# A change to a kernel

A Trainium2 kernel in raw Bass. Each change is traced through the code before it is run; then its result is given, and at the end why.

## The inputs

From the reference program:

~~~python
kernel_name = 'mk_flamingo_gated_d4_seqx_r4_675da3'
~~~

The reference program's inputs, by name, type and shape:

~~~text
x: float32 [8, 112, 512]
ctx_2048: float32 [8, 375, 512]
itok_BxS_0_1023: int32 [8, 112]
mask_BxSx4224_bf0: bool [8, 112, 1056]
g_xattn: float32 [4]
g_ffn: float32 [4]
L0_xattn_W_kvc: float32 [512, 128]
L0_xattn_W_dq: float32 [512, 192]
L0_xattn_W_uq: float32 [192, 2048]
L0_xattn_W_qr: float32 [192, 1024]
L0_xattn_W_uk: float32 [128, 2048]
L0_xattn_W_kr: float32 [128, 64]
L0_xattn_W_uv: float32 [128, 2048]
L0_xattn_W_o: float32 [2048, 512]
L0_ffn_wa: float32 [512, 16]
L0_ffn_rg: float32 [16, 512, 256]
L0_ffn_rgb: float32 [16, 256]
L0_ffn_rw1: float32 [16, 512, 256]
L0_ffn_rb1: float32 [16, 256]
L0_ffn_rw2: float32 [16, 256, 512]
L0_ffn_rb2: float32 [16, 512]
L0_ffn_sg: float32 [2, 512, 256]
L0_ffn_sgb: float32 [2, 256]
L0_ffn_sw1: float32 [2, 512, 256]
L0_ffn_sb1: float32 [2, 256]
L0_ffn_sw2: float32 [2, 256, 512]
L0_ffn_sb2: float32 [2, 512]
L1_xattn_Wq: float32 [512, 512]
L1_xattn_bq: float32 [512]
L1_xattn_Wk: float32 [512, 512]
L1_xattn_bk: float32 [512]
L1_xattn_Wv: float32 [512, 512]
L1_xattn_bv: float32 [512]
L1_xattn_Wo: float32 [512, 512]
L1_xattn_bo: float32 [512]
L1_ffn_gate_w: float32 [16, 512]
L1_ffn_w_gate: float32 [16, 512, 352]
L1_ffn_w_up: float32 [16, 512, 352]
L1_ffn_w_down: float32 [16, 352, 512]
L1_ffn_sw_gate: float32 [512, 704]
L1_ffn_sw_up: float32 [512, 704]
L1_ffn_sw_down: float32 [704, 512]
L2_xattn_decay: float32 []
L2_xattn_W_in: float32 [512, 512]
L2_xattn_b_in: float32 [512]
L2_xattn_W_out: float32 [512, 512]
L2_xattn_b_out: float32 [512]
L2_xattn_gamma: float32 [512]
L2_xattn_beta: float32 [512]
L2_ffn_gate_w: float32 [16, 512]
L2_ffn_w13: float32 [16, 704, 512]
L2_ffn_w2: float32 [16, 512, 352]
L2_ffn_sw13: float32 [1408, 512]
L2_ffn_sw2: float32 [512, 704]
L3_xattn_wq: float32 [512, 512]
L3_xattn_wk: float32 [512, 512]
L3_xattn_wv: float32 [512, 512]
L3_xattn_wo: float32 [512, 512]
L3_ffn_w1: float32 [1365, 512]
L3_ffn_w3: float32 [1365, 512]
L3_ffn_w2: float32 [512, 1365]
~~~

## The kernel

This version passes the check below. Parts that the changes do not touch are left out, as marked.

~~~python
from contextlib import ExitStack
import numpy as np
import concourse.bass as bass
from concourse import mybir
F32 = mybir.dt.float32
F32R = mybir.dt.float32r
I32 = mybir.dt.int32
U32 = mybir.dt.uint32
ALU = mybir.AluOpType
ACT = mybir.ActivationFunctionType
AX_X = mybir.AxisListType.X
B, TOK, D = 8, 112, 512
NT = B * TOK
HALF = NT // 2
KD = D // 128
T = 375
KT, TT = 3, 125
NEG = -1e30
LN_EPS = 1e-5
H, HD, KVC, QC, R = 16, 128, 128, 192, 64
# ... lines 21 to 28 left out
E = 16
CAP = 256
BLK = 128
def most_blocks(top_k):
    return (E + (NT * top_k - top_k) // BLK + 1) // 2 * 2
MAX_BLOCKS = most_blocks(6)
CLEARS = 2
# ... lines 36 to 38 left out
class Chip:
    def __init__(self, nc, ctx):
        self.nc = nc
        self.used = []
        def sb(name, shape, dt=F32):
            return ctx.enter_context(nc.sbuf_tensor(name, shape, dt))
# ... lines 45 to 48 left out
        self.ident = sb("ident", [128, 128])
        self.ones = sb("ones", [128, 128])
        self.before = sb("before", [TOK, TOK])
        self.tanh_g = sb("tanh_g", [128, 8])
        self.raw_g = sb("raw_g", [128, 8])
        self.eps = sb("eps", [128, 1])
# ... lines 55 to 61 stand in the diff
        self.table = sb("table", [1, 3 * MAX_BLOCKS + E + 1], I32)
        self.block_ids = sb("block_ids", [TOK, MAX_BLOCKS])
        self.thresholds = sb("thresholds", [TOK, 7])
        self.turns = sb("turns", [TOK, E])
# ... lines 66 to 73 stand in the diff
        self.ctx_loaded = nc.alloc_semaphore("ctx_loaded")
# ... lines 75 to 81 stand in the diff
        self.mv = sb("mv", [TOK, B, 2])
        self.sd = sb("sd", [TOK, B])
        self.rstd = sb("rstd", [TOK, B])
        self.context_life = ExitStack()
        self.ctxT = self.context_life.enter_context(nc.sbuf_tensor("ctxT", [128, KD, B * T], F32))
    def sems(self, stage, *names):
        own = [self.nc.alloc_semaphore(f"{stage}_{n}") for n in names]
        self.used += own
        return own
    def clear_semaphores(self):
        self.nc.clear_and_free_semaphores(self.used)
        self.used = []
        self.nc.all_engine_barrier()
# ... lines 95 to 100 stand in the diff
            sp.dma_start(s.x[:, :, :], d["x"].rearrange("b p d -> p b d")).then_inc(loaded, 16)
            sp.dma_start(s.raw_g[:, 0:4], d["g_xattn"].partition_broadcast(128)).then_inc(loaded, 16)
            sp.dma_start(s.raw_g[:, 4:8], d["g_ffn"].partition_broadcast(128)).then_inc(loaded, 16)
            if beside:
# ... lines 105 to 112 left out
        @block.gpsimd
        def _(pool):
            pool.memset(s.ident[:, :], 0.0).then_inc(made, 1)
# ... lines 116 to 128 stand in the diff
            pool.wait_ge(masked, 4)
            pool.tensor_copy(s.expert_ids[:, :], s.key_ids[:, 0:E])
            pool.tensor_copy(s.token_ids[:, :], s.ids_i[:, :])
# ... lines 132 to 148 stand in the diff
    with ExitStack() as ctx:
        stats_done, mv_done, sd_done, rstd_done, norm_done, tr_done = s.sems(
            name, "stats_done", "mv_done", "sd_done", "rstd_done", "norm_done", "tr_done")
        copied = s.sems(name, "copied")[0]
        block = ctx.enter_context(nc.Block())
# ... lines 154 to 158 left out
        def _(dve):
            for n in range(B + 4):
# ... lines 161 to 170 left out
                if n >= 4:
                    b = n - 4
                    dve.wait_ge(rstd_done, b + 1)
                    dve.tensor_scalar(s.xn[:, b, :], s.x[:, b, :], s.mv[:, b, 0:1], s.rstd[:, b:b + 1],
                                      ALU.subtract, ALU.mult).then_inc(norm_done, 1)
# ... lines 176 to 206 left out
def router_stage(nc, s, name, top_k, layer, softmax, eps, shared, ring, capacity=None):
    NB = most_blocks(top_k)
    width, func, biases = shared.width, shared.func, shared.biases
    chunks = chunks_of(width)
    FC = len(chunks)
    PIECES = 2 * FC
# ... lines 213 to 228 stand in the diff
            gates = sb("gates", [TOK, E + 2, B])
            gT = sb("gT", [E + 2, B * TOK])
        lmax = sb("lmax", [TOK, B])
# ... lines 232 to 238 left out
        top_i = sb("top_i", [TOK, B, 8], U32)
# ... lines 240 to 242 left out
        hot = sb("hot", [TOK, top_k, B, E])
        part = sb("part", [TOK, B, E])
        mix = sb("mix", [TOK, B, E]) if biases else None
        chosen = sb("chosen", [TOK, B, E])
# ... lines 247 to 253 stand in the diff
        blocks = sb("blocks", [TOK, E])
        upto = sb("upto", [TOK, E])
# ... lines 256 to 262 stand in the diff
        pairs = sb("pairs", [1, NB // 2])
        pair_count = sb("pair_count", [1, 1])
        logits = logits_of(s)
# ... lines 266 to 268 left out
        block = ctx.enter_context(nc.Block())
        @block.sync
        def _(sp):
            sp.dma_start(s.xn_rows.rearrange("(b p) d -> p b d", p=TOK), s.xn[:, :, :]).then_inc(rows_stored, 16)
            if biases:
                sp.dma_start(bg[:, :], biases[0][:, E, :]).then_inc(extra, 16)
                sp.dma_start(bu[:, :], biases[1][:, E, :]).then_inc(extra, 16)
                sp.dma_start(bd[:, :], biases[2]).then_inc(extra, 16)
# ... lines 277 to 295 stand in the diff
                half, (f0, fn) = q // FC, chunks[q % FC]
                if q >= 2:
                    pe.wait_ge(h_done, q - 1)
                for weight, out, done in ((wg, s.bank[2 * (q % 2)], g_done), (wu, s.bank[2 * (q % 2) + 1], u_done)):
# ... lines 300 to 305 left out
            def ranks_and_counts():
                pe.wait_ge(hot_done, 1)
# ... lines 308 to 310 left out
                pe.matmul(ranks, s.before[:, :], chosen[:, :, :].rearrange("p b e -> p (b e)"),
                          start=False, stop=True).then_inc(rank_done, 1)
            pe.wait_ge(shared.loaded[0], 16 * 4)
# ... lines 314 to 317 left out
            if biases:
                pe.wait_ge(gates_ready, 1)
                for b in range(B):
                    mm = pe.transpose(s.bank[6 + b // 4][0:E + 2, (b % 4) * TOK:(b % 4 + 1) * TOK], gates[:, :, b],
                                      s.ident[0:TOK, 0:TOK])
                mm.then_inc(gT_done, 1)
            for q in range(4, PIECES):
                gate_up(q)
            pe.wait_ge(ranks_read, 1)
# ... lines 327 to 333 stand in the diff
                    pe.wait_ge(y_added, b - 3)
                if biases:
                    pe.matmul(out, gT[:, b * TOK:(b + 1) * TOK], bd[:, :], start=True, stop=False)
                for c, (f0, fn) in enumerate(chunks):
# ... lines 338 to 346 stand in the diff
                act.wait_ge(step, 3)
                act.activation(expd[:, :, :], shifted[:, :, :], ACT.Exp).then_inc(exp_done, 1)
            else:
                act.activation(expd[:, :, :], logits, ACT.Exp, scale=-1.0).then_inc(exp_done, 1)
            if biases:
                act.wait_ge(extra, 48)
            for q in range(PIECES):
                f0, fn = chunks[q % FC]
                act.wait_ge(g_done, q + 1)
                if q >= 2:
                    act.wait_ge(h_done, q - 1)
                kind = dict(bias=bg[0:fn, q % FC:q % FC + 1]) if biases else {}
                act.activation(acted[0:fn, q % 2, :], s.bank[2 * (q % 2)][0:fn, 0:HALF], func, **kind).then_inc(act_done, 1)
            if biases:
                act.wait_ge(gT_done, 1)
# ... lines 362 to 365 left out
        def _(dve):
            chain = [0]
            def then(instruction):
                chain[0] += 1
                instruction.then_inc(step, 1)
                dve.wait_ge(step, chain[0])
# ... lines 372 to 375 left out
            def hidden(q):
                half, c, (f0, fn) = q // FC, q % FC, chunks[q % FC]
                dve.wait_ge(u_done, q + 1)
                dve.wait_ge(act_done, q + 1)
                out = hT[0:fn, c, half * HALF:(half + 1) * HALF]
                up = s.bank[2 * (q % 2) + 1][0:fn, 0:HALF]
                if biases:
                    dve.scalar_tensor_tensor(out=out, in0=up, scalar=bu[0:fn, c:c + 1], in1=acted[0:fn, q % 2, :],
                                             op0=ALU.add, op1=ALU.mult).then_inc(h_done, 1)
                else:
                    dve.tensor_tensor(out, up, acted[0:fn, q % 2, :], ALU.mult).then_inc(h_done, 1)
            then(dve.memset(running[:, 0, :], 0.0))
            if softmax:
                then(dve.tensor_reduce(lmax[:, :], logits, AX_X, ALU.max))
                then(dve.tensor_tensor(shifted[:, :, :], logits, over(lmax[:, :]), ALU.subtract))
                dve.wait_ge(exp_done, 1)
# ... lines 392 to 394 left out
            else:
                dve.wait_ge(exp_done, 1)
# ... lines 397 to 413 left out
            dve.sem_inc(hot_done, 1)
# ... lines 415 to 420 left out
            if biases:
                dve.wait_ge(extra, 48)
            hidden(0)
            if biases:
# ... lines 425 to 429 left out
                dve.tensor_copy(gates[:, 0:E, :].rearrange("p e b -> p b e"), mix[:, :, :]).then_inc(gates_ready, 1)
            then(dve.tensor_scalar(top[:, :, 0:top_k], top[:, :, 0:top_k], s.tanh_g[0:TOK, 4 + layer:5 + layer], None,
                                   ALU.mult))
            dve.wait_ge(rank_done, 1)
            if capacity:
                then(dve.tensor_scalar(kept[:, :, :], rank, float(capacity), None, ALU.is_lt))
                then(dve.tensor_scalar(counts[:, :], counted, float(capacity), None, ALU.min))
                then(dve.tensor_scalar(place[:, :, :], rank, float(capacity - 1), None, ALU.min))
# ... lines 438 to 440 left out
            dve.sem_inc(ranks_read, 1)
            then(dve.tensor_tensor(over_t[:, :, :], counts[:, :].unsqueeze(2).to_broadcast([TOK, E, 7]),
                                   s.thresholds[:, :].unsqueeze(1).to_broadcast([TOK, E, 7]), ALU.is_gt))
            then(dve.tensor_reduce(blocks[:, :], over_t[:, :, :], AX_X, ALU.add))
            then(dve.tensor_tensor_scan(upto[:, :], s.ones[0:TOK, 0:E], blocks[:, :], 0.0, ALU.mult, ALU.add))
            then(dve.tensor_tensor(first[:, :], upto[:, :], blocks[:, :], ALU.subtract))
            then(dve.tensor_scalar(first_slot[:, :], first[:, :], float(BLK), None, ALU.mult))
# ... lines 448 to 472 stand in the diff
            then(dve.tensor_scalar(s.table[0:1, MAX_BLOCKS:MAX_BLOCKS + NB], field[:, :], 1.0, None, ALU.add))
            then(dve.tensor_tensor(field[:, :], expert[:, :], parity[:, :], ALU.add))
            then(dve.tensor_scalar(field[:, :], field[:, :], -1.0, load_inc(layer) / 2, ALU.add, ALU.mult))
            then(dve.tensor_scalar(s.table[0:1, 2 * MAX_BLOCKS:2 * MAX_BLOCKS + NB], field[:, :], 1.0, None, ALU.add))
            then(dve.memset(s.table[0:1, 3 * MAX_BLOCKS:3 * MAX_BLOCKS + 2], 0))
            then(dve.tensor_copy(s.table[0:1, 3 * MAX_BLOCKS + 2:3 * MAX_BLOCKS + E], first[0:1, 1:E - 1]))
            then(dve.tensor_tensor(pairs[:, :], upto[0:1, E - 1:E].to_broadcast([1, NB // 2]), s.twos[0:1, 0:NB // 2],
# ... lines 480 to 511 stand in the diff
        load_gate_up(sp, self.dram, e, self.wg[:, v, :, :], self.wu[:, v, :, :], self.w_loaded[v])
    def load_biases(self, sp, e, v):
        rows = self.biases[bass.ds(e, 1)].rearrange("o i f -> o (i f)").to_broadcast([BLK, 2 * self.width])
        sp.dma_start(self.bias_rows[:, v, :, :].rearrange("p i f -> p (i f)"), rows).then_inc(self.w_loaded[v], 16)
    def load_down(self, sp, e, v):
        load_down(sp, self.dram, e, self.width, self.wd[:, v, :, :], self.d_loaded[v])
        if self.biases is not None:
            sp.sem_inc(self.d_loaded[v], 16)
    def load_first(self, sp):
        for v in range(2):
            sp.sem_inc(self.w_loaded[v], 1)
            sp.sem_inc(self.d_loaded[v], 1)
# ... lines 524 to 527 left out
class Shared:
    def __init__(self, nc, ctx, s, name, w_gate, w_up, w_down, width, func, biases=None):
        self.name, self.dram, self.width, self.func, self.biases = name, (w_gate, w_up, w_down), width, func, biases
        FC = len(chunks_of(width))
        self.w = [[ctx.enter_context(nc.sbuf_tensor(f"{name}_shared_{n}{i}", shape, F32))
                   for n, shape in (("g", [128, KD, width]), ("u", [128, KD, width]), ("d", [128, FC, D]))] for i in range(2)]
        self.loaded = s.sems(name, "shared0", "shared1")
        self.stored = s.sems(name, "stored0", "stored1")
# ... lines 536 to 553 left out
def pairs_less_one(eng, s, top_k):
    at = 3 * MAX_BLOCKS + E
    return eng.value_load(s.table[0:1, at:at + 1], min_val=1, max_val=most_blocks(top_k) // 2 - 1)
def combine_stage(nc, s, name, shared, layer, top_k):
    width, func, biases = shared.width, shared.func, shared.biases
    chunks = chunks_of(width)
    FC = len(chunks)
    PIECES = 2 * FC
    DEPTH = 4
    with ExitStack() as ctx:
        def sb(n, shape, dt=F32):
            return ctx.enter_context(nc.sbuf_tensor(f"{name}_{n}", shape, dt))
        g_done, u_done, act_done, h_done, y_done, y_added, extra, combined, outputs_stored = s.sems(
            name, "g_done", "u_done", "act_done", "h_done", "y_done", "y_added", "extra", "combined", "outputs_stored")
        spare = sb("spare", [128, 1])
        gathered = s.sems(name, *[f"gathered{j}" for j in range(DEPTH)])
# ... lines 570 to 574 left out
        rows = sb("rows", [TOK, DEPTH, D])
        block = ctx.enter_context(nc.Block())
        @block.sync
        def _(sp):
            if biases:
                sp.dma_start(bg[:, :], biases[0][:, E + 1, :]).then_inc(extra, 16)
# ... lines 581 to 592 left out
        def _(pe):
# ... lines 594 to 603 left out
            for b in range(B):
                pe.wait_ge(h_done, FC * (1 + b // (B // 2)))
                if b >= 4:
                    pe.wait_ge(y_added, b - 3)
# ... lines 608 to 612 left out
        def _(act):
            pairs = pairs_less_one(act, s, top_k)
            for v in range(2):
                act.wait_ge(shared.stored[v], pairs * 16 + 17)
            act.copy(spare[:, :], s.ones[:, 0:1]).then_inc(outputs_stored, 1)
            if biases:
                act.wait_ge(extra, 32)
            for q in range(PIECES):
                f0, fn = chunks[q % FC]
                act.wait_ge(g_done, q + 1)
                if q >= 2:
                    act.wait_ge(h_done, q - 1)
                kind = dict(bias=bg[0:fn, q % FC:q % FC + 1]) if biases else {}
                act.activation(acted[0:fn, q % 2, :], s.bank[2 * (q % 2)][0:fn, 0:HALF], func, **kind).then_inc(act_done, 1)
        @block.vector
        def _(dve):
            added = [0]
            def combine_some(upto, own=0):
                if own:
                    dve.wait_ge(y_added, own)
# ... lines 633 to 641 left out
            if biases:
                dve.wait_ge(extra, 32)
            for q in range(PIECES):
                half, c, (f0, fn) = q // FC, q % FC, chunks[q % FC]
                dve.wait_ge(u_done, q + 1)
                dve.wait_ge(act_done, q + 1)
                out = hT[0:fn, c, half * HALF:(half + 1) * HALF]
                up = s.bank[2 * (q % 2) + 1][0:fn, 0:HALF]
                if biases:
                    dve.scalar_tensor_tensor(out=out, in0=up, scalar=bu[0:fn, c:c + 1], in1=acted[0:fn, q % 2, :],
                                             op0=ALU.add, op1=ALU.mult).then_inc(h_done, 1)
                else:
                    dve.tensor_tensor(out, up, acted[0:fn, q % 2, :], ALU.mult).then_inc(h_done, 1)
                combine_some(5 * (q + 1))
            rest = top_k * B - added[0]
            for b in range(B):
                dve.wait_ge(y_done, b + 1)
                dve.wait_ge(combined, added[0])
                dve.scalar_tensor_tensor(out=s.x[:, b, :], in0=s.bank[4 + b % 4][0:TOK, :],
                                         scalar=s.tanh_g[0:TOK, 4 + layer:5 + layer], in1=s.x[:, b, :],
                                         op0=ALU.mult, op1=ALU.add).then_inc(y_added, 1)
                combine_some(top_k * B - rest + (b + 1) * rest // B, own=b + 1)
def routed_blocks_stage(nc, s, name, layer, top_k, ring, shared, width, func):
    chunks = chunks_of(width)
    FC = len(chunks)
# ... lines 667 to 682 stand in the diff
        if bias_rows is not None:
            biased_g, biased_u = sb("biased_g", [BLK, 2, width]), sb("biased_u", [BLK, 2, width])
        hT = sb("hT", [128, 2, FC, BLK])
        y = sb("y", [BLK, 2, D])
        bank_g, bank_u, bank_x, bank_h, bank_y = s.bank[0:2], s.bank[2:4], s.bank[4], s.bank[5], s.bank[6:8]
        block = ctx.enter_context(nc.Block())
        def over_blocks(eng, first, step, last):
            pairs = pairs_less_one(eng, s, top_k)
            first()
            with eng.Fori(0, pairs) as i:
                step(i * 2 + 1, 1, i)
# ... lines 694 to 696 left out
        def _(sp):
            with sp.Fori(1, E // 2) as i:
                for v in range(2):
                    free_at = sp.value_load(s.table[0:1, bass.ds(i * 2 + (3 * MAX_BLOCKS + v), 1)], min_val=0,
                                            max_val=MAX_BLOCKS)
                    sp.wait_ge(u_done, free_at + 2)
                    ring.load_gate_up(sp, i * 2 + v, v)
                    if bias_rows is not None:
                        sp.wait_ge(h_done, free_at + 2)
                        ring.load_biases(sp, i * 2 + v, v)
                    sp.wait_ge(y_done, free_at + 2)
                    ring.load_down(sp, i * 2 + v, v)
        @block.gpsimd
# ... lines 710 to 721 stand in the diff
        @block.tensor
        def _(pe):
            pe.sem_inc(tx_done, 2)
            pe.sem_inc(u_done, 2)
            pe.sem_inc(th_done, 2)
            pe.sem_inc(y_done, 2)
            def turn_x(n, v, m):
                pe.wait_ge(xg_loaded[v], m * 16 + 16)
                pe.wait_ge(xT_copied, n + 1)
                for k in range(KD):
                    mm = pe.transpose(bank_x[:, k * BLK:(k + 1) * BLK], xg[:, v, k * 128:(k + 1) * 128], s.ident[:, :])
                mm.then_inc(tx_done, 1)
# ... lines 734 to 737 left out
            def gate_up(n, v, m, entry):
                at, need = entry
                for w in range(2):
                    pe.wait_ge(w_loaded[w], need[w])
                pe.wait_ge(xT_copied, n + 2)
                pe.wait_ge(h_done, n + 1)
# ... lines 744 to 749 left out
            def turn_h(n, v, m):
                pe.wait_ge(h_done, n + 3)
# ... lines 752 to 755 left out
            def down(n, v, m, entry):
                at, need = entry
                for w in range(2):
                    pe.wait_ge(d_loaded[w], need[w])
# ... lines 760 to 770 left out
            def step(n, v, m):
# ... lines 772 to 785 left out
        def _(act):
            act.sem_inc(xT_copied, 1)
            act.sem_inc(stored[0], 1)
            act.sem_inc(stored[1], 1)
# ... lines 790 to 794 left out
            def hidden(n, v, m):
                act.wait_ge(g_done if bias_rows is None else g_biased, n + 1)
                act.wait_ge(h_done, n + 1)
                gate = bank_g[v][:, 0:width] if bias_rows is None else biased_g[:, v, :]
                act.activation(acted[:, v, :], gate, func).then_inc(act_done, 1)
# ... lines 800 to 806 left out
            def step(n, v, m):
# ... lines 808 to 816 left out
        def _(dve):
# ... lines 818 to 820 left out
            def add_biases(n, v):
                at = dve.value_load(s.table[0:1, bass.ds(n, 1)], min_val=0, max_val=1)
                rows = [bias_rows[:, bass.ds(at, 1), j, :].rearrange("p o f -> p (o f)") for j in range(2)]
# ... lines 824 to 853 left out
            def step(n, v, m):
# ... lines 855 to 863 left out
def routed_ffn(nc, s, d, layer, top_k, width, func, softmax, eps, capacity=None):
# ... lines 865 to 867 left out
    with ExitStack() as own:
        shared = Shared(nc, own, s, f"f{layer}", *dram, width, func, biases)
        with ExitStack() as of_ring:
            gate_loaded = s.sems(f"r{layer}", "gate_loaded")[0]
            ring = Ring(nc, of_ring, s, f"f{layer}r", dram, width, bias_rows)
# ... lines 873 to 880 left out
class DecayedSums:
    def __init__(self, nc, ctx, s):
        def sb(n, shape):
            return ctx.enter_context(nc.sbuf_tensor(f"l2s_{n}", shape, F32))
        self.s = s
        self.loaded, self.exp_done, self.step, self.summed = s.sems("l2s", "loaded", "exp_done", "step", "summed")
# ... lines 887 to 895 left out
    def exponential(self, act):
        act.wait_ge(self.loaded, 16)
        act.activation(self.decay_exp[:, :], self.decay[:, :], ACT.Exp, scale=-1.0).then_inc(self.exp_done, 1)
    def coefficients(self, dve):
        s, chain = self.s, [0]
        def then(instruction):
            chain[0] += 1
            instruction.then_inc(self.step, 1)
            dve.wait_ge(self.step, chain[0])
        then(dve.memset(self.ones[:, :], 1.0))
        dve.wait_ge(self.exp_done, 1)
# ... lines 907 to 920 left out
class ProjectWeights:
    def __init__(self, nc, ctx, s):
        def sb(n, shape, dt=F32):
            return ctx.enter_context(nc.sbuf_tensor(f"l0w_{n}", shape, dt))
        self.loaded = s.sems("l0w", "loaded")[0]
# ... lines 926 to 928 left out
        self.ids = sb("ids", [TOK, B], I32)
        self.sin = sb("sin", [128, T])
    def load(self, sp, d, a):
        for dst, src in ((self.dq[:, :, :], d["l0_w_dq"].rearrange("(k p) n -> p k n", p=128)),
                         (self.kvc[:, :, :], d["l0_w_kvc"].rearrange("(k p) n -> p k n", p=128)),
                         (self.kr[:, :, :], d["l0_w_kr"]), (a.cos[:, :], d["cos"]), (self.sin[:, :], d["sin"]),
                         (self.ids[:, :], d["ids"]), (a.sin_from[:, :], d["sin_from"])):
            sp.dma_start(dst, src).then_inc(self.loaded, 16)
def latent_project_stage(nc, s, d, a, w):
    with ExitStack() as ctx:
        def sb(n, shape, dt=F32):
            return ctx.enter_context(nc.sbuf_tensor(f"l0p_{n}", shape, dt))
        (kv_done, kv_copied, rot_done, rot_mul, rot_added, tr_done, tr_copied, q_done, ids_f) = s.sems(
            "l0p", "kv_done", "kv_copied", "rot_done", "rot_mul", "rot_added", "tr_done",
            "tr_copied", "q_done", "ids_f")
        q_copied = s.sems("l0p", "q_copied")[0]
        masked = a.masked
        w_kvc, w_kr, w_dq, ids_i, loaded = w.kvc, w.kr, w.dq, w.ids, w.loaded
        part = sb("part", [128, 2, 2, T])
        ids = sb("ids", [TOK, B])
        low = sb("low", [TOK, 2, T])
        sums = DecayedSums(nc, ctx, s)
        block = ctx.enter_context(nc.Block())
        @block.sync
        def _(sp):
            sums.load(sp, d)
            a.load_weights(sp, d, 0)
            clear_scratch(sp, s)
        @block.tensor
        def _(pe):
            pe.wait_ge(loaded, 112)
            for q in range(4):
                m, half = q // 2, q % 2
                for k in range(KD):
# ... lines 963 to 966 left out
            for b in range(B + 1):
                if b < B:
                    if b < 2:
                        pe.wait_ge(q_copied, b + 1)
# ... lines 971 to 976 left out
                if b >= 1:
                    c = b - 1
                    pe.wait_ge(kv_copied, c + 1)
                    if c == 0:
                        pe.wait_ge(q_copied, 4)
# ... lines 982 to 993 left out
        def _(act):
            sums.exponential(act)
            for q in range(4):
                act.wait_ge(q_done, q + 1)
                dst = (a.qcT0, a.qcT1)[q // 2]
                act.activation(dst[:, (q % 2) * HALF:(q % 2 + 1) * HALF], s.bank[q][:, 0:HALF], ACT.Copy)\
                   .then_inc(q_copied, 1)
# ... lines 1001 to 1011 left out
        def _(dve):
            sums.coefficients(dve)
            dve.wait_ge(s.ctx_loaded, 16 * KD)
            for b in range(B):
# ... lines 1016 to 1019 left out
                for v, table in enumerate((a.cos, w.sin)):
                    dve.tensor_tensor(part[:, b % 2, v, :], s.bank[2 + 2 * (b % 2) + v][:, 0:T], table[:, :],
                                      ALU.mult).then_inc(rot_mul, 1)
                dve.wait_ge(rot_mul, 2 * (b + 1))
                dve.tensor_tensor(a.krT[:, b * T:(b + 1) * T], part[:, b % 2, 0, :], part[:, b % 2, 1, :],
                                  ALU.add).then_inc(rot_added, 1)
        @block.gpsimd
        def _(pool):
            pool.wait_ge(loaded, 112)
            pool.tensor_copy(ids[:, :], ids_i[:, :]).then_inc(ids_f, 1)
            pool.wait_ge(ids_f, 1)
            for b in range(B):
                pool.tensor_scalar(low[:, 0, :], s.key_ids[:, :], ids[:, b:b + 1], -float(LOOKBACK),
                                  ALU.subtract, ALU.is_ge).then_inc(masked, 1)
                pool.tensor_scalar(low[:, 1, :], s.key_ids[:, :], ids[:, b:b + 1], 0.0,
                                  ALU.subtract, ALU.is_le).then_inc(masked, 1)
                pool.wait_ge(masked, 4 * b + 2)
                pool.tensor_tensor(a.mask[:, b, :], low[:, 0, :], low[:, 1, :], ALU.add).then_inc(masked, 1)
                pool.wait_ge(masked, 4 * b + 3)
                pool.tensor_scalar(a.mask[:, b, :], a.mask[:, b, :], -2.0, -NEG / SCALE0, ALU.add, ALU.mult)\
                    .then_inc(masked, 1)
def latent_attention_stage(nc, s, d, a):
    N = B * GH
    with ExitStack() as ctx:
        def sb(n, shape, dt=F32):
            return ctx.enter_context(nc.sbuf_tensor(f"l0a_{n}", shape, dt))
        (w_done, w_copied, qr_done, qr_mul, qr_added, s_done, s_masked, shift, e_done, inv_done, p_done,
         pt_done, pt_copied, z_done, z_copied, y_done, y_added) = s.sems(
# ... lines 1048 to 1055 left out
        shared = sb("shared", [128, 2 * KT * GH * TOK])
        part = shared[:, 0:4 * HALF].rearrange("p (i v n) -> p i v n", i=2, v=2)
# ... lines 1058 to 1081 left out
        def _(pe):
            pe.sem_inc(qr_done, 1)
# ... lines 1084 to 1215 left out
        def _(dve):
# ... lines 1217 to 1219 left out
            def rotate(g, i):
# ... lines 1221 to 1228 left out
                for q in range(4):
                    to, of = slice(32 * q, 32 * q + 32), slice(32 * (q ^ 1), 32 * (q ^ 1) + 32)
# ... lines 1231 to 1281 left out
class HeadWeights:
    def __init__(self, nc, ctx, s):
        def sb(n, shape):
            return ctx.enter_context(nc.sbuf_tensor(f"l1w_{n}", shape, F32))
# ... lines 1286 to 1298 left out
def heads_attention_stage(nc, s, d, w):
    N = B * GH
    VB = 128
    with ExitStack() as ctx:
        def sb(n, shape, dt=F32):
            return ctx.enter_context(nc.sbuf_tensor(f"l1a_{n}", shape, dt))
# ... lines 1305 to 1502 left out
class Recurrence:
    def __init__(self, nc, ctx, s):
        def sb(n, shape):
            return ctx.enter_context(nc.sbuf_tensor(f"l2a_{n}", shape, F32))
# ... lines 1507 to 1522 left out
def recurrence_stage(nc, s, r):
    with ExitStack() as ctx:
        def sb(n, shape):
            return ctx.enter_context(nc.sbuf_tensor(f"l2r_{n}", shape, F32))
# ... lines 1527 to 1533 left out
        rows = sb("rows", [B, D])
# ... lines 1535 to 1611 left out
def cache_attention_stage(nc, s, d, w, t):
    with ExitStack() as ctx:
        def sb(n, shape, dt=F32):
            return ctx.enter_context(nc.sbuf_tensor(f"l3a_{n}", shape, dt))
# ... lines 1616 to 1652 left out
        def _(pe):
# ... lines 1654 to 1680 left out
            def turn(b):
# ... lines 1682 to 1684 left out
                for t in range(KT + 1):
                    rows = TT if t < KT else TOK
# ... lines 1687 to 1802 left out
def ternary_ffn_stage(nc, s, d, t):
# ... lines 1804 to 1807 left out
    PIECES = 2 * L3_CHUNKS
    with ExitStack() as ctx:
        def sb(n, shape, dt=F32):
            return ctx.enter_context(nc.sbuf_tensor(f"f3_{n}", shape, dt))
        below_done, tern_done, xhi_done, xlo_done, g_done, u_done, act_done, h_done, hi_done, lo_done, y_done, y_added = s.sems(
# ... lines 1813 to 1894 left out
        def _(dve):
# ... lines 1896 to 1908 left out
            def hidden(n):
                dve.wait_ge(u_done, n + 1)
                dve.wait_ge(act_done, n + 1)
                if n >= 2:
                    dve.wait_ge(hi_done, n - 1)
                    dve.wait_ge(lo_done, n - 1)
                dve.scalar_tensor_tensor(out=h[:, n % 2, :], in0=s.bank[2 * (n % 2) + 1][:, 0:HALF],
                                         scalar=t.scale[:, 1:2], in1=acted[:, n % 2, :],
                                         op0=ALU.mult, op1=ALU.mult).then_inc(h_done, 1)
# ... lines 1918 to 1947 left out
        (stored,) = s.sems("store", "stored")
# ... lines 1949 to 1953 left out
class Latent:
    def __init__(self, nc, ctx, s):
        def sb(name, shape):
            return ctx.enter_context(nc.sbuf_tensor(f"l0_{name}", shape, F32))
# ... lines 1958 to 1963 left out
        self.masked, self.w_loaded = s.sems("l0", "masked", "w_loaded")
# ... lines 1965 to 1982 left out
class Ternary:
    def __init__(self, nc, ctx):
        def sb(name, shape):
            return ctx.enter_context(nc.sbuf_tensor(f"l3_{name}", shape, F32))
# ... lines 1987 to 2073 left out
    for name, routed, shared in (("wg", "rg", "sg"), ("wu", "rw1", "sw1"), ("wd", "rw2", "sw2")):
        d["l0_" + name] = c(np.concatenate([f["L0_ffn_" + routed], f["L0_ffn_" + shared]]))
    for name, routed, shared in (("bg", "rgb", "sgb"), ("bu", "rb1", "sb1")):
# ... lines 2077 to 2087 left out
    for name, routed, shared in (("wg", "w_gate", "sw_gate"), ("wu", "w_up", "sw_up")):
# ... lines 2089 to 2109 left out
def kernel(**inputs):
# ... lines 2111 to 2114 left out
    dram = {k[3:]: nc.dram_tensor(k, v.shape, mybir.dt.from_np(v.dtype), kind="ExternalInput").ap()
# ... lines 2116 to 2119 left out
~~~

## The check

Each version is built for the chip and then run in the instruction-level simulator with its race detector on. The run must end, and the outputs must be finite and agree with the reference within bounds. A version can fail by a data race, a semaphore race, a deadlock, NaN or inf, wrong values, a read of memory that it has not written, or a refusal by the build. The simulator fills memory that was never written with NaN and refuses most reads of bytes that still belong to an earlier tile. The race detector takes semaphore waits and drains, with what follows from them, as order. Queue order serves between TensorE's matmuls and transposes, except in the row-tile case below; on another engine it does not order a compute instruction's write after an earlier compute instruction's read, whatever the distance. It also counts as data races, when nothing orders them, two engines on one PSUM bank and 32-partition quadrant, reads included; two matmuls from different row tiles of one tiling mode into one bank and quadrant; and two Pool instructions in which different Q7 cores both read or both write the same 16 partitions, the cores being counted from each operand's start partition. A wait on an engine's compute instruction covers its earlier compute instructions. Most reads of SBUF or PSUM bytes last written under another tensor's name are refused, padding included.

## Change 1, to the kernel above

~~~diff
--- before.py
+++ after.py
@@ -55,7 +55,6 @@
         self.expert_ids = sb("expert_ids", [TOK, E])
         self.gate_w = sb("gate_w", [128, KD, E])
         self.slots = sb("slots", [TOK, 6, B], U32)
-        self.slots_in = sb("slots_in", [TOK, 6, B], U32)
         self.weights = sb("weights", [TOK, B, 8])
         self.token_ids = sb("token_ids", [TOK, B])
         self.slot_tokens = sb("slot_tokens", [BLK, MAX_BLOCKS], U32)
@@ -66,8 +65,8 @@
         self.twos = sb("twos", [TOK, MAX_BLOCKS // 2])
         self.xn_rows = nc.dram_tensor("xn_rows", (NT, D), F32, kind="Internal").ap()
         self.slot_rows = nc.dram_tensor("slot_rows", (MAX_BLOCKS * BLK, D), F32, kind="Internal").ap()
-        self.slot_list = nc.dram_tensor("slot_list", (MAX_BLOCKS * BLK, 1), F32, kind="Internal").ap()
-        self.zeros = sb("zeros", [128, D])
+        self.places = sb("places", [TOK, BLK])
+        self.block_starts = sb("block_starts", [TOK, MAX_BLOCKS])
         self.ctx_sums = sb("ctx_sums", [128, KD, B])
         self.coef_sum = sb("coef_sum", [128, 1])
         self.ternary = Ternary(nc, ctx)
@@ -75,7 +74,6 @@
         self.cleared = nc.alloc_semaphore("cleared")
         self.banks = ctx.enter_context(nc.psum_tensor("bank", [128, 8, 512], F32))
         self.bank = [self.banks[:, i, :] for i in range(8)]
-        self.iota_i = sb("iota_i", [TOK, T], I32)
         self.key_ids = sb("key_ids", [TOK, T])
         self.ids_i = sb("ids_i", [TOK, B], I32)
         self.stats = sb("stats", [TOK, B, 6])
@@ -95,6 +93,7 @@
 def setup_stage(nc, s, d, beside=None):
     with ExitStack() as ctx:
         loaded, made, masked = s.sems("setup", "loaded", "made", "masked")
+        iota_i = ctx.enter_context(nc.sbuf_tensor("iota_i", [TOK, T], I32))
         block = ctx.enter_context(nc.Block())
         @block.sync
         def _(sp):
@@ -116,33 +115,33 @@
             pool.memset(s.before[:, :], 1.0).then_inc(made, 1)
             pool.memset(s.ones[:, :], 1.0)
             pool.memset(s.eps[:, :], LN_EPS)
-            pool.iota(s.iota_i[:, :], pattern=[[1, T]], base=0, channel_multiplier=0).then_inc(made, 1)
+            pool.iota(iota_i[:, :], pattern=[[1, T]], base=0, channel_multiplier=0).then_inc(made, 1)
             pool.wait_ge(made, 3)
             pool.affine_select(out=s.ident[:, :], in_=s.ident[:, :], compare_op=ALU.not_equal, fill=1.0,
                                base=0, pattern=[[-1, 128]], channel_multiplier=1)
             pool.affine_select(out=s.before[:, :], in_=s.before[:, :], compare_op=ALU.is_gt, fill=0.0,
                                base=0, pattern=[[1, TOK]], channel_multiplier=-1)
-            pool.tensor_copy(s.key_ids[:, :], s.iota_i[:, :]).then_inc(masked, 1)
+            pool.tensor_copy(s.key_ids[:, :], iota_i[:, :]).then_inc(masked, 1)
             pool.iota(s.ids_i[:, :], pattern=[[TOK, B]], base=0, channel_multiplier=1).then_inc(masked, 1)
             pool.memset(s.turns[:, :], -1.0).then_inc(masked, 1)
-            pool.memset(s.zeros[:, :], 0.0).then_inc(masked, 1)
-            pool.wait_ge(masked, 4)
+            pool.wait_ge(masked, 3)
             pool.tensor_copy(s.expert_ids[:, :], s.key_ids[:, 0:E])
             pool.tensor_copy(s.token_ids[:, :], s.ids_i[:, :])
             pool.tensor_copy(s.block_ids[:, :], s.key_ids[:, 0:MAX_BLOCKS])
             pool.tensor_scalar(s.thresholds[:, :], s.key_ids[:, 0:7], float(BLK), None, ALU.mult).then_inc(masked, 1)
             pool.tensor_scalar(s.twos[:, :], s.key_ids[:, 0:MAX_BLOCKS // 2], 2.0, None, ALU.mult)
+            pool.tensor_copy(s.places[:, :], s.key_ids[:, 0:BLK])
+            pool.tensor_scalar(s.block_starts[:, :], s.key_ids[:, 0:MAX_BLOCKS], float(BLK), None, ALU.mult)
             pool.memset(s.turns[:, :].rearrange("p (e two) -> p e two", two=2)[:, :, 1], 1.0)
-            pool.wait_ge(masked, 5)
+            pool.wait_ge(masked, 4)
             pool.memset(s.turns[:, 0:1], 0.0)
             pool.memset(s.thresholds[:, 0:1], -1.0)
-def clear_scratch(sp, s):
+def clear_scratch(sp, s, zeros):
     shape = [BLK, MAX_BLOCKS // CLEARS, D]
     for i in range(CLEARS):
         rows = s.slot_rows[i * shape[0] * shape[1]:(i + 1) * shape[0] * shape[1], :]
-        sp.dma_start(rows.rearrange("(n p) d -> p n d", p=BLK), s.zeros[:, :].unsqueeze(1).to_broadcast(shape))\
+        sp.dma_start(rows.rearrange("(n p) d -> p n d", p=BLK), zeros[:, :].unsqueeze(1).to_broadcast(shape))\
           .then_inc(s.cleared, 16)
-    sp.dma_start(s.slot_list.rearrange("(n p) o -> n (p o)", p=BLK), s.zeros[0:MAX_BLOCKS, 0:BLK]).then_inc(s.cleared, 16)
 def logits_of(s):
     return s.bank[4][0:TOK, 0:B * E].rearrange("p (b e) -> p b e", b=B)
 def layernorm_stage(nc, s, name, beside=None, gate_loaded=None):
@@ -213,16 +212,22 @@
     with ExitStack() as ctx:
         def sb(n, shape, dt=F32):
             return ctx.enter_context(nc.sbuf_tensor(f"{name}_{n}", shape, dt))
-        (exp_done, step, hot_done, rank_done, rows_stored, ranks_read, slots_ready, scattered,
-         listed, turned, g_done, u_done, act_done, h_done, y_done, y_added, extra, own_added, gates_ready, gT_done,
+        (exp_done, step, hot_done, rank_done, rows_stored, ranks_read, split, ones_made, listed,
+         tokens_ready, chosen_ids, g_done, u_done, act_done, h_done, y_done, y_added, extra, own_added, gates_ready, gT_done,
          gT_copied) = s.sems(
             name, "exp_done", "step", "hot_done", "rank_done", "rows_stored", "ranks_read",
-            "slots_ready", "scattered", "listed", "turned", "g_done", "u_done", "act_done", "h_done", "y_done",
+            "split", "ones_made", "listed", "tokens_ready", "chosen_ids", "g_done", "u_done", "act_done", "h_done", "y_done",
             "y_added", "extra", "own_added", "gates_ready", "gT_done", "gT_copied")
         wg, wu, wd = shared.w[0]
         acted = sb("acted", [128, 2, HALF])
         hT = sb("hT", [128, FC, NT])
-        slot_list = sb("slot_list", [MAX_BLOCKS, BLK])
+        slot_all = sb("slot_all", [TOK, top_k, B])
+        slot_i = sb("slot_i", [TOK, top_k, B], U32)
+        in_block = sb("in_block", [TOK, top_k, B])
+        start_of = sb("start_of", [TOK, top_k, B])
+        at_place = sb("at_place", [TOK, 2, B // 2, BLK], F32R)
+        in_blocks = sb("in_blocks", [TOK, B // 2, NB])
+        token_in = sb("token_in", [TOK, 2, B // 2, NB], F32R)
         if biases:
             bg, bu = sb("bg", [128, FC]), sb("bu", [128, FC])
             bd = sb("bd", [E + 2, D])
@@ -247,7 +252,6 @@
         running = sb("running", [TOK, B + 1, E])
         kept = sb("kept", [TOK, B, E])
         place = sb("place", [TOK, B, E])
-        slot_f = sb("slot_f", [TOK, B])
         kept_k = sb("kept_k", [TOK, B])
         counts = sb("counts", [TOK, E])
         over_t = sb("over_t", [TOK, E, 7])
@@ -256,7 +260,6 @@
         first = sb("first", [TOK, E])
         first_slot = sb("first_slot", [TOK, E])
         at = sb("at", [1, NB, E])
-        at_turn = sb("at_turn", [1, NB, E])
         expert = sb("expert", [1, NB])
         parity = sb("parity", [1, NB])
         field = sb("field", [1, NB])
@@ -277,19 +280,18 @@
             load_shared(sp, shared, 1)
             ring.load_first(sp)
             sp.wait_ge(rows_stored, 16)
-            sp.wait_ge(scattered, 16 * top_k * B)
-            sp.dma_start(slot_list[:, :], s.slot_list.rearrange("(n p) o -> n (p o)", p=BLK)).then_inc(listed, 16)
         @block.gpsimd
         def _(pool):
-            slots, bound = s.slots, {}
-            if capacity:
-                slots, bound = s.slots_in, dict(bounds_check=NB * BLK - 1, oob_is_err=False)
-            pool.wait_ge(s.cleared, 16 * (CLEARS + 1))
-            for k in range(top_k):
-                pool.wait_ge(slots_ready, k + 1)
-                for b in range(B):
-                    pool.indirect_dma_start(s.slot_list, bass.IndirectOffsetOnAxis(ap=slots[:, k, b:b + 1], axis=0),
-                                            s.token_ids[:, b:b + 1], None, **bound).then_inc(scattered, 16)
+            pool.wait_ge(s.cleared, 16 * CLEARS)
+            pool.wait_ge(tokens_ready, 1)
+            for v in range(2):
+                pool.tensor_copy(ring.ids[:, v:v + 1], s.slot_tokens[:, v:v + 1]).then_inc(chosen_ids, 1)
+            pool.wait_ge(rows_stored, 16)
+            for v in range(2):
+                pool.wait_ge(chosen_ids, v + 1)
+                pool.indirect_dma_start(ring.xg[:, v, :], None, s.xn_rows,
+                                        bass.IndirectOffsetOnAxis(ap=ring.ids[:, v:v + 1], axis=0))\
+                    .then_inc(ring.xg_loaded[v], 16)
         @block.tensor
         def _(pe):
             def gate_up(q, between=None):
@@ -327,7 +329,17 @@
             if biases:
                 pe.wait_ge(extra, 48)
                 pe.wait_ge(gT_copied, 2)
+            def list_slots():
+                pe.wait_ge(h_done, PIECES)
+                for i in range(2 * top_k):
+                    pe.wait_ge(ones_made, 2 * (i + 1))
+                    for b in range(B // 2):
+                        mm = pe.matmul(s.bank[0][:, 0:NB], at_place[:, i % 2, b, :], token_in[:, i % 2, b, :],
+                                       start=(i == 0 and b == 0), stop=(i == 2 * top_k - 1 and b == B // 2 - 1))
+                    mm.then_inc(listed, 1)
             for b in range(B):
+                if b == B // 4:
+                    list_slots()
                 out = s.bank[4 + b % 4][0:TOK, :]
                 pe.wait_ge(h_done, FC * (1 + b // (B // 2)))
                 if b >= 4:
@@ -338,9 +350,6 @@
                     mm = pe.matmul(out, hT[0:fn, c, b * TOK:(b + 1) * TOK], wd[0:fn, c, :],
                                    start=(c == 0 and not biases), stop=(c == FC - 1))
                 mm.then_inc(y_done, 1)
-            pe.wait_ge(listed, 16)
-            pe.transpose(s.bank[0][:, 0:MAX_BLOCKS], slot_list[:, :], s.ident[0:MAX_BLOCKS, 0:MAX_BLOCKS])\
-              .then_inc(turned, 1)
         @block.scalar
         def _(act):
             if softmax:
@@ -448,25 +457,47 @@
             then(dve.tensor_tensor(place[:, :, :], place[:, :, :], each_tile(first_slot[:, :]), ALU.add))
             for k in range(top_k):
                 then(dve.tensor_tensor(part[:, :, :], hot[:, k, :, :], place[:, :, :], ALU.mult))
-                then(dve.tensor_reduce(slot_f[:, :], part[:, :, :], AX_X, ALU.add))
-                then(dve.tensor_copy(s.slots[:, k, :], slot_f[:, :]))
+                then(dve.tensor_reduce(slot_all[:, k, :], part[:, :, :], AX_X, ALU.add))
+                then(dve.tensor_copy(s.slots[:, k, :], slot_all[:, k, :]))
                 if capacity:
                     then(dve.tensor_tensor(part[:, :, :], hot[:, k, :, :], kept[:, :, :], ALU.mult))
                     then(dve.tensor_reduce(kept_k[:, :], part[:, :, :], AX_X, ALU.add))
                     then(dve.tensor_tensor(top[:, :, k], top[:, :, k], kept_k[:, :], ALU.mult))
                     then(dve.tensor_scalar(kept_k[:, :], kept_k[:, :], -1.0, -float(NB * BLK), ALU.add, ALU.mult))
-                    then(dve.tensor_tensor(slot_f[:, :], slot_f[:, :], kept_k[:, :], ALU.add))
-                    then(dve.tensor_copy(s.slots_in[:, k, :], slot_f[:, :]))
-                dve.sem_inc(slots_ready, 1)
-                if k < 2:
-                    hidden(k + 1)
+                    then(dve.tensor_tensor(slot_all[:, k, :], slot_all[:, k, :], kept_k[:, :], ALU.add))
+                if k == 0:
+                    hidden(1)
+            then(dve.tensor_copy(slot_i[:, :, :], slot_all[:, :, :]))
+            then(dve.tensor_scalar(slot_i[:, :, :], slot_i[:, :, :], BLK - 1, None, ALU.bitwise_and))
+            then(dve.tensor_copy(in_block[:, :, :], slot_i[:, :, :]))
+            then(dve.tensor_tensor(start_of[:, :, :], slot_all[:, :, :], in_block[:, :, :], ALU.subtract))
+            def one_hots(i):
+                k, of = i // 2, slice(i % 2 * (B // 2), (i % 2 + 1) * (B // 2))
+                if i >= 2:
+                    dve.wait_ge(listed, i - 1)
+                dve.tensor_tensor(at_place[:, i % 2, :, :], s.places[:, :].unsqueeze(1).to_broadcast([TOK, B // 2, BLK]),
+                                  in_block[:, k, of].unsqueeze(2).to_broadcast([TOK, B // 2, BLK]),
+                                  ALU.is_equal).then_inc(ones_made, 1)
+                if i:
+                    dve.wait_ge(ones_made, 2 * i)
+                dve.tensor_tensor(in_blocks[:, :, :],
+                                  s.block_starts[:, 0:NB].unsqueeze(1).to_broadcast([TOK, B // 2, NB]),
+                                  start_of[:, k, of].unsqueeze(2).to_broadcast([TOK, B // 2, NB]),
+                                  ALU.is_equal).then_inc(split, 1)
+                dve.wait_ge(split, i + 1)
+                dve.tensor_tensor(token_in[:, i % 2, :, :], in_blocks[:, :, :],
+                                  s.token_ids[:, of].unsqueeze(2).to_broadcast([TOK, B // 2, NB]),
+                                  ALU.mult).then_inc(ones_made, 1)
+            hidden(2)
+            one_hots(0)
+            one_hots(1)
             hidden(3)
             ids = s.block_ids[0:1, 0:NB].unsqueeze(2).to_broadcast([1, NB, E])
             then(dve.tensor_tensor(at[:, :, :], ids, first[0:1, :].unsqueeze(1).to_broadcast([1, NB, E]), ALU.is_ge))
             then(dve.tensor_reduce(expert[:, :], at[:, :, :], AX_X, ALU.add))
-            then(dve.tensor_tensor(at_turn[:, :, :], at[:, :, :],
+            then(dve.tensor_tensor(at[:, :, :], at[:, :, :],
                                    s.turns[0:1, :].unsqueeze(1).to_broadcast([1, NB, E]), ALU.mult))
-            then(dve.tensor_reduce(parity[:, :], at_turn[:, :, :], AX_X, ALU.add))
+            then(dve.tensor_reduce(parity[:, :], at[:, :, :], AX_X, ALU.add))
             then(dve.tensor_copy(s.table[0:1, 0:NB], parity[:, :]))
             then(dve.tensor_tensor(field[:, :], expert[:, :], parity[:, :], ALU.subtract))
             then(dve.tensor_scalar(field[:, :], field[:, :], 1.0, load_inc(layer) / 2, ALU.add, ALU.mult))
@@ -480,32 +511,38 @@
                                    ALU.is_gt))
             then(dve.tensor_reduce(pair_count[:, :], pairs[:, :], AX_X, ALU.add))
             then(dve.tensor_scalar(s.table[0:1, 3 * MAX_BLOCKS + E:], pair_count[:, :], -1.0, None, ALU.add))
+            for q in range(4, PIECES):
+                hidden(q)
+            for i in range(2, 2 * top_k):
+                one_hots(i)
             if biases:
                 for b in range(B):
                     dve.scalar_tensor_tensor(out=s.x[:, b, :], in0=s.xn[:, b, :],
                                              scalar=s.tanh_g[0:TOK, 4 + layer:5 + layer], in1=s.x[:, b, :],
                                              op0=ALU.mult, op1=ALU.add).then_inc(own_added, 1)
                 dve.wait_ge(own_added, B)
-            for q in range(4, PIECES):
-                hidden(q)
             for b in range(B):
+                if b == B // 4:
+                    dve.wait_ge(listed, 2 * top_k)
+                    dve.tensor_copy(s.slot_tokens[:, 0:NB], s.bank[0][:, 0:NB]).then_inc(tokens_ready, 1)
                 dve.wait_ge(y_done, b + 1)
                 dve.scalar_tensor_tensor(out=s.x[:, b, :], in0=s.bank[4 + b % 4][0:TOK, :],
                                          scalar=s.tanh_g[0:TOK, 4 + layer:5 + layer], in1=s.x[:, b, :],
                                          op0=ALU.mult, op1=ALU.add).then_inc(y_added, 1)
-            dve.wait_ge(turned, 1)
-            dve.tensor_copy(s.slot_tokens[:, :], s.bank[0][:, 0:MAX_BLOCKS])
 def load_inc(layer):
     return 16 * (3 if layer == 0 else 2)
 class Ring:
     def __init__(self, nc, ctx, s, name, dram, width, biases):
-        def sb(n, shape):
-            return ctx.enter_context(nc.sbuf_tensor(f"{name}_{n}", shape, F32))
+        def sb(n, shape, dt=F32):
+            return ctx.enter_context(nc.sbuf_tensor(f"{name}_{n}", shape, dt))
         self.dram, self.width, self.biases = dram, width, biases
         self.wg = sb("wg", [128, 2, KD, width])
         self.wu = sb("wu", [128, 2, KD, width])
         self.wd = sb("wd", [128, 2, len(chunks_of(width)), D])
         self.bias_rows = sb("bias_rows", [BLK, 2, 2, width]) if biases is not None else None
+        self.ids = sb("ids", [BLK, 2], U32)
+        self.xg = sb("xg", [BLK, 2, D])
+        self.xg_loaded = s.sems(name, "xg_loaded0", "xg_loaded1")
         self.w_loaded = s.sems(name, "w_loaded0", "w_loaded1")
         self.d_loaded = s.sems(name, "d_loaded0", "d_loaded1")
     def load_gate_up(self, sp, e, v):
@@ -667,16 +704,15 @@
     with ExitStack() as ctx:
         def sb(n, shape, dt=F32):
             return ctx.enter_context(nc.sbuf_tensor(f"{name}_{n}", shape, dt))
-        (ids_copied, xg_loaded0, xg_loaded1, tx_done, xT_copied, g_done, u_done, act_done,
+        (ids_copied, tx_done, xT_copied, g_done, u_done, act_done,
          h_done, th_done, hT_copied, y_done, y_copied) = s.sems(
-            name, "ids_copied", "xg_loaded0", "xg_loaded1", "tx_done", "xT_copied", "g_done",
+            name, "ids_copied", "tx_done", "xT_copied", "g_done",
             "u_done", "act_done", "h_done", "th_done", "hT_copied", "y_done", "y_copied")
         g_biased, u_biased = s.sems(name, "g_biased", "u_biased")
-        w_loaded, d_loaded, xg_loaded, stored = ring.w_loaded, ring.d_loaded, (xg_loaded0, xg_loaded1), shared.stored
+        w_loaded, d_loaded, xg_loaded, stored = ring.w_loaded, ring.d_loaded, ring.xg_loaded, shared.stored
         wg, wu, wd, bias_rows = ring.wg, ring.wu, ring.wd, ring.bias_rows
-        ids = sb("ids", [BLK, 2], U32)
+        ids, xg = ring.ids, ring.xg
         spare = sb("spare", [BLK, 1])
-        xg = sb("xg", [BLK, 2, D])
         xT = sb("xT", [128, 2, KD, BLK])
         acted = sb("acted", [BLK, 2, width])
         h = sb("h", [BLK, 2, width])
@@ -710,12 +746,12 @@
         def _(pool):
             pairs = pairs_less_one(pool, s, top_k)
             pool.memset(spare[:, :], 0.0)
-            with pool.Fori(0, pairs + 1) as i:
+            with pool.Fori(1, pairs + 1) as i:
                 for v in range(2):
                     n = i * 2 + v
                     pool.wait_ge(tx_done, n + 1)
                     pool.tensor_copy(ids[:, v:v + 1], s.slot_tokens[:, bass.ds(n, 1)]).then_inc(ids_copied, 1)
-                    pool.wait_ge(ids_copied, n + 1)
+                    pool.wait_ge(ids_copied, n - 1)
                     pool.tensor_tensor(spare[:, :], spare[:, :], spare[:, :], ALU.add)
                     pool.indirect_dma_start(xg[:, v, :], None, s.xn_rows,
                                             bass.IndirectOffsetOnAxis(ap=ids[:, v:v + 1], axis=0)).then_inc(xg_loaded[v], 16)
@@ -941,7 +977,8 @@
         (kv_done, kv_copied, rot_done, rot_mul, rot_added, tr_done, tr_copied, q_done, ids_f) = s.sems(
             "l0p", "kv_done", "kv_copied", "rot_done", "rot_mul", "rot_added", "tr_done",
             "tr_copied", "q_done", "ids_f")
-        q_copied = s.sems("l0p", "q_copied")[0]
+        q_copied, emptied = s.sems("l0p", "q_copied", "emptied")
+        zeros = sb("zeros", [128, D])
         masked = a.masked
         w_kvc, w_kr, w_dq, ids_i, loaded = w.kvc, w.kr, w.dq, w.ids, w.loaded
         part = sb("part", [128, 2, 2, T])
@@ -953,7 +990,8 @@
         def _(sp):
             sums.load(sp, d)
             a.load_weights(sp, d, 0)
-            clear_scratch(sp, s)
+            sp.wait_ge(emptied, 1)
+            clear_scratch(sp, s, zeros)
         @block.tensor
         def _(pe):
             pe.wait_ge(loaded, 112)
@@ -1025,6 +1063,7 @@
                                   ALU.add).then_inc(rot_added, 1)
         @block.gpsimd
         def _(pool):
+            pool.memset(zeros[:, :], 0.0).then_inc(emptied, 1)
             pool.wait_ge(loaded, 112)
             pool.tensor_copy(ids[:, :], ids_i[:, :]).then_inc(ids_f, 1)
             pool.wait_ge(ids_f, 1)
~~~

### Trace

1. The hunks, in the diff's order.
 - Chip: drops `slots_in`, `slot_list` (DRAM), `zeros` and `iota_i`; adds `places` [112,128] and `block_starts` [112,58].
 - setup: `iota_i` becomes local to the stage, and the `masked` counts shift from 4/5 to 3/4.
 - `clear_scratch`: takes `zeros` as an argument; the slot_list clear is gone, so `cleared` ends at 32.
 - router: new sems `split`, `ones_made`, `tokens_ready`, `chosen_ids`; one-hot matmuls into bank 0 replace the scatter; Pool does the first two gathers.
 - router DVE: new slot arithmetic, `at` reused in place, hidden pieces moved.
 - Ring: gains `ids`, `xg`, `xg_loaded`.
 - routed blocks: the Pool loop starts at 1 and its wait is `n - 1`.
 - latent_project: `zeros` is a stage tensor, set by Pool and signalled by `emptied`.

2. Setup counts. key_ids copy gives masked 1, ids_i iota 2, turns memset 3, and `wait_ge(masked, 3)` covers all three. thresholds gives 4. After `wait_ge(masked, 4)` the writes are `turns[:, 0:1]`, disjoint from the odd columns set just before, and `thresholds[:, 0:1]`, covered by the wait. `MAX_BLOCKS` is (16 + 5370//128 + 1)//2*2 = 58. The slices 0:58 and 0:128 of key_ids lie inside 375 columns. `iota_i` is read only by the key_ids copy, which wait 3 covers. This part closes.

3. Slot arithmetic. For slot 300: `slot_i` = 300, AND 127 gives 44, `start_of` = 256, matching block_starts column 2. A dropped token under capacity adds NB*128, so its start is at least NB*128 and no column 0..NB-1 matches; it contributes 0. The AND acts on U32 in SBUF, and each step goes through `then`. Token numbers reach 895, and `token_ids[:, of]` pairs b with the same half of B as `in_block[:, k, of]`. The largest integer needs 10 bits, and each sum has at most one nonzero product. Values hold.

4. `one_hots` buffers. i=0: ones_made 1, split 1, ones_made 2. i=1: at_place gives 3, the wait for 2 covers token_in(0), which read `in_blocks`; then split 2 and ones_made 4. i=2: `wait_ge(listed, 1)` frees slot 0. Last i=2k-1: listed >= 2k-2 frees slot 1. PE waits 2, 4, ..., 4k before its matmuls. DVE is strict FIFO by the Trainium skill's page on TensorE, so the 2i-th increment is token_in(i-1)'s. Closed.

5. Can PE and DVE block each other? PE does y for b=0 and 1 into banks 4 and 5, then enters `list_slots` at b=2 and waits for h_done PIECES. DVE issues hidden 0, 1, 2, 3, then 4.. before `one_hots(2)`, so PE gets there. DVE asks listed i-1 while PE supplies i-1 from ones_made 2(i-1). DVE's `y_done` waits come after every one_hot; PE needs y_added only from b=4. No cycle.

6. Bank 0. Earlier users are gate_up pieces with even q, read by ACT. `hidden` waits act_done, so h_done PIECES orders ACT's last read before the list matmuls. The group has one start (i=0, b=0) and one stop, and nothing else writes bank 0 meanwhile. DVE reads after listed 2*top_k. Output [128, NB] fits one 2 KiB bank. Operands are both F32R in SBUF.

7. First gathers. tokens_ready 1 orders `slot_tokens`; chosen_ids 1 and 2 order ids; rows_stored 16 orders xn_rows. xg_loaded[v] reaches 16, and PE's turn with m=0 waits 16. In the routed stage the first trip has n=2: tx_done >= 3 means turn 0 finished, so xg[0] and ids[0] are free; ids_copied becomes 1 and the wait is n-1 = 1. For n=3 it is 2. The last n is 2*pairs+1 <= NB-1, inside the columns written. The tensors live in Ring, which spans both stages. Closed.

8. `zeros` in latent_project. First read: Pool `memset(zeros).then_inc(emptied, 1)`, SP `wait_ge(emptied, 1)`, then two DMAs that each read `zeros` [128,512] broadcast over 29 blocks and increment `s.cleared` by 16. The write before the read is ordered.

9. What orders the end of that read? `zeros = sb("zeros", [128, D])` enters the stage's `ctx`, so its 2 KiB per partition is freed when latent_project_stage exits. The SP body ends with `clear_scratch(sp, s, zeros)` and no wait after it. The diff adds no wait on `s.cleared` in this stage. Its shown wait is `pool.wait_ge(s.cleared, 16 * CLEARS)` in router_stage, after the attention stage. A wait already hidden in the project stage would have had to be needed by nothing, since `zeros` was a Chip tensor before.

10. Does the block's end close it? Engines finishing issue is not DMA completion: the Trainium skill's DMA page says the ordering an author has is the completion semaphore. The code follows this elsewhere: the router's SP ends with `sp.wait_ge(rows_stored, 16)`, and combine waits `shared.stored` before leaving. Those DMAs write 58*128*512*4 = 15.2 MB, which at the page's 436 GB/s needs about 35 us, and they come last in SP's queue.

11. Who takes the bytes next? latent_attention_stage allocates its own set, among it `shared` [128, 2*KT*GH*TOK], large and used by compute engines from the start (`part` is a view of it for the rotation). `zeros` was the first `sb` of the project stage, so it sits at the low end of that stage's own tensors. Exact addresses are not printed, but a large stage allocated over the released region very probably covers it. Its writes have no semaphore path from the clearing DMAs' reads. The result is a write after an unordered DMA read; if the data moved too, slot_rows would also get nonzero rows.

12. Weighing. The matmul listing, the buffer rotation, the early gathers and the setup counts close. The clearing DMAs' source is freed with its completion unwaited until the router, so the forecast is a data race between the DMA reads of `zeros` and attention-stage writes. The remaining doubt is the allocation addresses and what a block's end covers.

Verdict before the run: it fails with a data race (chance of passing: 23 in 100).

### Result

The version failed with a data race.

~~~text
RaceCondition: Single-core race (core 0)
WRITE(l0a_vo) without proper synchronization with prior op READ(l0p_zeros) that updates cleared to 32, but this WRITE only waited on cleared >= 0. The prior op is SDMA packets on HWDGE queue of SP (qSPDynamicHW) engines 0,1,2,3,4,5,6,7,8,9,10,11,12,13,14,15 (#22 on engine 0).
Prior Instruction I-280 :  SP DMACopy out=[dt.float32@slot_rows_set+1900544:[[512, 128], [65536, 29], [1, 512]]] in=[dt.float32@l0p_zeros_set:[[512, 128], [0, 29], [1, 512]]] queue=qSPDynamicHW mode=Copy oob_is_err=True cce_op=AluOpType.bypass single_packet=False ant_dge_precooked=True  update:S[cleared]+=16
Current Instruction I-1190 : ACT Activation wait:S[l0a_w_done]>=R[Activation_tmp_1187] out=[dt.float32@l0a_vo_set+1024:[[2048, 128], [1, 512]]] in=[dt.float32@bank_set+2048:[[4096, 128], [1, 512]], 0, 1, 0] func=ActivationFunctionType.Copy  update:S[l0a_w_copied]++1
~~~

## Trying a fix

Step 9 found it. READ(l0p_zeros) is clearing DMA I-280, which takes `cleared` to 32; WRITE(l0a_vo), I-1190 on ACT, waited only for 0. The stage must wait for 32 before it frees `zeros`. Waiting on SP keeps the tensor local, as the change intended.

~~~diff
--- before.py
+++ after.py
@@ -993,4 +993,5 @@
             sp.wait_ge(emptied, 1)
             clear_scratch(sp, s, zeros)
+            sp.wait_ge(s.cleared, 16 * CLEARS)
         @block.tensor
         def _(pe):
~~~

Two DMAs add 16 each, so 32 is reachable and means both reads of `zeros` ended; the stage's end then carries SP's wait to the other engines. `emptied` depends only on Pool's first instruction, so no cycle arises, and no space is added. The remaining risk is a second fault in the listing matmuls or early gathers that this race hid, or an end of block that passes on less than assumed. The counts traced there close, so passing is likely. Chance of passing: 82 in 100.

The patched version passed the check.

The run confirms that a wait for 32 on `cleared` before the stage closes ends the race; the patched version was not run on a chip. The patch cures the fault and keeps `zeros` local. It gives up the overlap of the clears with the attention stage, since SP holds the end of the project stage for both. The same wait could stand at the end of `clear_scratch`.

## Why change 1 failed

The rule comes from the message and the code: an engine may rewrite bytes that a DMA reads only once that read is ordered before the write; a wait on that DMA's completion, its own or one that it inherits, does this. The Trainium skill's DMA page likewise names the completion semaphore as the order an author has.

Before the change, `self.zeros` in `Chip` lived as long as the kernel and no later tensor took its bytes, so the clears needed no wait before the router's.

On a chip nothing orders the two either. If a clear runs late, `slot_rows` takes attention values instead of zeros. Whether timing would expose it was not run.

The trace in hindsight. Steps 9 to 11 decided it.

Step 10 is wrong to offer "combine waits `shared.stored` before leaving" as a stage draining its own DMAs. That wait stands near the head of combine's ACT body and covers the routed stage's stores.

Step 11 guessed the addresses and put `shared` forward as one candidate; the message names `l0a_vo`. Step 9's argument about a hidden wait was inference over left-out lines; `cleared >= 0` settles it for the write that the message names.

The matmul listing, `one_hots` rotation, early gathers and slot arithmetic that the trace closed also stand in the patched version, which passed the check.

To carry over. When a change moves a DMA's source from a kernel-long tensor to one scoped to a stage, check that a wait for the DMA's full completion count is ordered before the first engine write of a later tensor to those bytes, not only that the source is written before the DMA is issued. The end of the scope is the simplest place for that wait, but not the only one.
